# A change to a kernel

A Trainium2 kernel in raw Bass for eight cores. Each change is traced through the code before it is run; then its result is given, and at the end why.

## The inputs

The reference program's inputs, by name, type and shape, before any split over the cores:

~~~text
x: float32 [32, 128, 128]
ctx_1024: float32 [32, 77, 128]
g_xattn: float32 [2]
g_ffn: float32 [2]
L0_xattn_Wq: float32 [128, 128]
L0_xattn_Wkv: float32 [128, 256]
L0_xattn_Wo: float32 [128, 128]
L0_xattn_bo: float32 [128]
L0_ffn_W_enc: float32 [128, 256]
L0_ffn_b_enc: float32 [256]
L0_ffn_W_s2c: float32 [256, 64]
L0_ffn_b_s2c: float32 [64]
L0_ffn_Wr: float32 [64, 8]
L0_ffn_br: float32 [8]
L0_ffn_W1: float32 [8, 64, 128]
L0_ffn_b1: float32 [8, 128]
L0_ffn_W2: float32 [8, 128, 64]
L0_ffn_b2: float32 [8, 64]
L0_ffn_W_c2s: float32 [64, 256]
L0_ffn_b_c2s: float32 [256]
L0_ffn_W_dec: float32 [256, 128]
L0_ffn_b_dec: float32 [128]
L0_ffn_ln_g: float32 [128]
L0_ffn_ln_b: float32 [128]
L1_xattn_Wq: float32 [128, 128]
L1_xattn_bq: float32 [128]
L1_xattn_Wk: float32 [128, 128]
L1_xattn_bk: float32 [128]
L1_xattn_Wv: float32 [128, 128]
L1_xattn_bv: float32 [128]
L1_ffn_Wg: float32 [8, 128]
L1_ffn_routing_bias: float32 [8]
L1_ffn_W1: float32 [8, 341, 128]
L1_ffn_W2: float32 [8, 341, 128]
L1_ffn_W3: float32 [8, 128, 341]
L1_ffn_Ws1: float32 [341, 128]
L1_ffn_Ws2: float32 [341, 128]
L1_ffn_Ws3: float32 [128, 341]
~~~

## The kernel

This version passes the check below. Parts that the changes do not touch are left out, as marked.

~~~python
from contextlib import ExitStack
import numpy as np
import concourse.bass as bass
from concourse import mybir
CORES = 8
BATCHES, T, S, D = 32, 128, 77, 128
B = BATCHES // CORES
NB = 2
G = B // NB
GT = NB * T
AT, AS = B * T, B * S
HEADS = 16
# ... lines 13 to 17 left out
VP = 3 * (HD + 1)
E0, K0, M0, EH0, H0 = 8, 2, 64, 128, 256
E1, K1, H1 = 8, 4, D * 2 * 4 // 3
CH = -(-(E1 + 1) * H1 // 128)
W1C = CH * 128
GATED = -(-E1 * H1 // 128)
ORDER = [*range(GATED, CH), *range(GATED), *range(CH)]
EPS = 1e-5
ALU = mybir.AluOpType
ACT = mybir.ActivationFunctionType
AX = mybir.AxisListType
F32 = mybir.dt.float32
F32R = mybir.dt.float32r
BF16 = mybir.dt.bfloat16
F16 = mybir.dt.float16
def _columns(parts):
    at, n = {}, 0
    for name, width in parts:
        at[name] = (n, n + width)
        n += width
    return at, n
CC, NC_COLS = _columns((("ident", 128), ("cosq", T), ("sinq", T), ("cosk", S), ("sink", S), ("mask", NQ),
                        ("tri", E0 * E0)))
WA, NA_COLS = _columns((("q", D), ("qp", D), ("k", D), ("kp", D), ("v", D), ("o", D)))
WS, NS_COLS = _columns((("w1", E0 * EH0), ("w2", E0 * 2 * M0), ("c2s", H0), ("b2", 2 * M0)))
# ... lines 43 to 54 stand in the diff
class Signal:
    def __init__(self, sem, per):
        self.sem, self.per = sem, per
    def upto(self, g, k=None):
        return g * self.per + (self.per if k is None else k)
class Norm:
    def __init__(self, signal, sb, name, groups, n, tile, *stages):
        self.n, self.tile = n, tile
        self.stats = sb(f"{name}_stats", [128, groups * n, 6])
        self.mv = sb(f"{name}_mv", [128, groups * n, 2])
        self.work = sb(f"{name}_work", [128, 3, groups * n])
        self.steps = signal(f"{name}_steps", 2 * n + 2)
        self.rows, self.turned, self.full, self.high, self.low = (
            signal(f"{name}_{stage}", n if stage == "rows" else 1) if stage in stages else None
            for stage in ("rows", "turned", "full", "high", "low"))
    def mean(self, g, t):
        return self.mv[:, g * self.n + t, 0:1]
    def inverse(self, g, t):
        return self.work[:, 2, g * self.n + t:g * self.n + t + 1]
    def vector_stat(self, nc, g, t):
        nc.vector.bn_stats(self.stats[:, g * self.n + t, :], self.tile(g, t)).then_inc(self.steps.sem, 1)
    def vector_moment(self, nc, dve, g, t):
        dve.wait_ge(self.steps.sem, self.steps.upto(g, t + 1))
        nc.vector.bn_aggr(self.mv[:, g * self.n + t, :], self.stats[:, g * self.n + t, :]).then_inc(self.steps.sem, 1)
    def vector_moments(self, nc, dve, g):
# ... lines 80 to 90 left out
    def vector_rows(self, nc, dve, g, out):
        dve.wait_ge(self.steps.sem, self.steps.upto(g))
        for t in range(self.n):
            nc.vector.tensor_scalar(out[:, t, :], self.tile(g, t), self.mean(g, t), self.inverse(g, t),
                                    ALU.subtract, ALU.mult).then_inc(self.rows.sem, 1)
# ... lines 96 to 100 left out
    def scalar_full(self, nc, act, g, bank, out):
        act.wait_ge(self.turned.sem, self.turned.upto(g))
        nc.scalar.copy(out, bank[:, 0:self.n * T]).then_inc(self.full.sem, 1)
    def scalar_high(self, nc, act, g, bank, high):
        act.wait_ge(self.turned.sem, self.turned.upto(g))
        nc.scalar.copy(high, bank[:, 0:self.n * T]).then_inc(self.high.sem, 1)
    def vector_low(self, nc, dve, g, bank, high, low):
        dve.wait_ge(self.high.sem, self.high.upto(g))
        nc.vector.tensor_tensor(low, bank[:, 0:self.n * T], high.bitcast(F32), ALU.subtract).then_inc(self.low.sem, 1)
# ... lines 110 to 119 left out
        last = nc.vector.tensor_scalar(v, t, -0.5, 0.5, ALU.mult, ALU.add)
    elif step == "invert":
        last = nc.vector.reciprocal(v, v)
    elif step == "less":
        last = nc.vector.tensor_scalar(t, v, -1.0, None, ALU.add)
    else:
        last = nc.vector.tensor_tensor(t, t, t, ALU.mult)
    last.then_inc(unfold.sem, 1)
class Router:
# ... lines 129 to 159 left out
    def vector_shift(self, nc, dve, g):
# ... lines 161 to 167 left out
        nc.vector.tensor_tensor(self.d[:, :, :], self.lg[:, :, :], self.wide(self.top), ALU.subtract)\
            .then_inc(self.steps.sem, 1)
    def scalar_exp(self, nc, act, g):
        act.wait_ge(self.steps.sem, self.steps.upto(g, 2))
        if self.by_tanh:
            nc.scalar.activation(self.ex[:, :, :], self.d[:, :, :], ACT.Tanh, scale=TANH_SCALE).then_inc(self.exp.sem, 1)
# ... lines 174 to 178 left out
    def vector_step(self, nc, dve, g, i):
# ... lines 180 to 215 left out
        else:
            n = self.n
            dve.wait_ge(self.steps.sem, self.steps.upto(g, 8))
            nc.vector.tensor_tensor(self.parts[:, :, n:n + E0].bitcast(F32R), self.d[:, :, :], self.parts[:, :, 0:E0],
                                    ALU.subtract).then_inc(self.steps.sem, 1)
# ... lines 221 to 225 left out
    def scalar_keep(self, nc, act, g, bank, out):
        act.wait_ge(self.turned.sem, self.turned.upto(g))
        nc.scalar.copy(out, bank[:, 0:GT]).then_inc(self.ready.sem, 1)
def split_product(nc, out, w_high, w_low, m_high, m_low, start, stop):
    nc.tensor.matmul(out, w_low, m_high, start=start, stop=False)
    nc.tensor.matmul(out, w_high, m_low, start=False, stop=False)
    return nc.tensor.matmul(out, w_high, m_high, start=False, stop=stop)
TURN_LAG = 2
TAIL = 5
ROUTER_STEPS = {21: (0, 6), 22: (6, 10), 23: (10, 13)}
DOWN_LAG = 3
def build(nc, x_d, ctxt_d, gates_d, wa_d, rows_d, const_d, ws_d, wf_d, wl_d, sel0_d, sel1_d, w1_d, w2_d, w3_d, out_d):
    with ExitStack() as ctx:
        def sb(name, shape, dt=F32):
            return ctx.enter_context(nc.sbuf_tensor(name, shape, dt))
        def signal(name, per=1):
            return Signal(ctx.enter_context(nc.semaphore(name)), per)
        x = sb("x", [T, B, D])
        ctxt = sb("ctxt", [D, AS])
        const = sb("const", [128, NC_COLS])
        g_raw = sb("g_raw", [128, 4])
        tg = sb("tg", [128, 4])
        rows_in = sb("rows_in", [128, 2 * D])
        one_row = sb("one_row", [128, T])
        wf = sb("wf", [128, NF_COLS])
        wl = sb("wl", [128, NL_COLS])
# ... lines 252 to 257 stand in the diff
        exponent = sb("exponent", [128, B])
        sel0 = sb("sel0", [128, E0 * 128], F32R)
        banks = [ctx.enter_context(nc.psum_tensor(f"bank_{n}", [128, 512], F32)) for n in range(8)]
        def cc(name):
            a, b = CC[name]
            return const[:, a:b]
        def wcol(name, i=0, n=None, rows=128):
            a, b = WF[name]
            return wf[0:rows, a:b] if n is None else wf[0:rows, a + i * n:a + (i + 1) * n]
        def lcol(name):
            a, b = WL[name]
            return wl[:, a:b]
        def ws_parts(name, i, n=128):
            a = WK[name][0] + i * n
            return wsh[:, a:a + n], wsl[:, a:a + n]
        ident = cc("ident")
        const_in, x_in, wa_in, ctx_in = (signal(f"{n}_in", 16) for n in ("const", "x", "wa", "ctx"))
# ... lines 275 to 281 stand in the diff
        gate_tanh = signal("gate_tanh")
        zeroed = signal("zeroed")
        exponent_set = signal("exponent_set")
        sel0_zeroed, parts_zeroed, sel1_zeroed, rows_zeroed = (
            signal("sel0_zeroed"), signal("parts_zeroed", 2), signal("sel1_zeroed"), signal("rows_zeroed", 2))
        idle_ready = signal("idle_ready")
        half_b = sb("half_b", [128, 4])
        gl = sb("gl", [128, 2, D])
        f_xn = sb("f_xn", [T, G, NB, D])
        f_xt = sb("f_xt", [D, G, GT])
        te, tm = sb("te", [128, 2, GT]), sb("tm", [128, 2, GT])
        half_w = sb("half_w", [128, 2 * 2 * M0 + 2 * D])
        ones = sb("ones", [128, 128])
        idle = sb("idle", [128, 512], BF16)
        c_bias, dec_row = sb("c_bias", [128, 1]), sb("dec_row", [128, D])
# ... lines 297 to 303 stand in the diff
        d_norm = Norm(signal, sb, "d_norm", G, NB, lambda g, t: bank_dec[g][:, t * D:(t + 1) * D])
        router0 = Router(signal, sb, "router0", K0, cc("tri"), ident, 0, False)
        halves, gl_ready = signal("halves", 2), signal("gl_ready")
        bias_made, bias_ready = signal("bias_made"), signal("bias_ready", 2)
        enc_made, enc_tanh = signal("enc_made"), signal("enc_tanh", 2)
# ... lines 309 to 315 stand in the diff
        top, tot = sb("top", [T, NB]), sb("tot", [T, NB])
        xh1, xl1 = sb("xh1", [D, G, GT], F32R), sb("xl1", [D, G, GT], F32R)
        gt1 = sb("gt1", [128, G, GT], F32R)
        a_norm = Norm(signal, sb, "a_norm", G, NB, lambda g, t: x[:, g * NB + t, :], "rows", "turned", "full")
        b_norm = Norm(signal, sb, "b_norm", G, NB, lambda g, t: x[:, g * NB + t, :], "rows", "turned", "full", "high",
                      "low")
        router1 = Router(signal, sb, "router1", K1, cc("tri"), ident, 1, True)
        small_ready = signal("small_ready", 4)
        k1_made, k1_ready, v1_made, v1_ready = (signal(n) for n in ("k1_made", "k1_ready", "v1_made", "v1_ready"))
        q1_made, q1_ready, s_made, s_top, ss1_ready, ex1_ready, ex1_tanh = (
            signal(n) for n in ("q1_made", "q1_ready", "s_made", "s_top", "ss1_ready", "ex1_ready", "ex1_tanh"))
        ex1_halved, ex1_inverse, ex1_unfold = (signal(n) for n in ("ex1_halved", "ex1_inverse", "ex1_unfold"))
        tot_steps, p_turned, pt_ready, o_made, a_bias = (
            signal("tot_steps", 3), signal("p_turned"), signal("pt_ready"), signal("o_made"), signal("a_bias"))
        a_done, l1_made = signal("a_done", NB), signal("l1_made")
        h1_made, h2_made, gate_made, si_ready, ab_ready, ag_ready, down_made = (
            signal(n, CH) for n in ("h1_made", "h2_made", "gate_made", "si_ready", "ab_ready", "ag_ready", "down_made"))
        w3_in = [signal(f"w3_in_{i}", 16) for i in range(PARTS)]
        od_ready, od_turned, x_out, stored = signal("od_ready"), signal("od_turned"), signal("x_out"), signal("stored", 16)
        a0_norm = Norm(signal, sb, "a0_norm", 1, B, lambda g, t: x[:, t, :], "rows")
        x_turned, xt_ready = signal("x_turned"), signal("xt_ready")
        k_made, kcs, kf_ready, kb_ready = signal("k_made", 2), signal("kcs", 2), signal("kf_ready"), signal("kb_ready", NQ - 1)
        kb_last = signal("kb_last")
        v_made, v_part, v_rest, v_third = signal("v_made"), signal("v_part", 2), signal("v_rest"), signal("v_third")
        q_made, qcs = signal("q_made", 2), signal("qcs", 2)
# ... lines 341 to 349 left out
        with ExitStack() as a0:
            def sb0(name, shape, dt=F32):
                return a0.enter_context(nc.sbuf_tensor("a0_" + name, shape, dt))
# ... lines 353 to 355 left out
            qc = sb0("qc", [D, AT])
            qz = sb0("qz", [D, QUADS, AT])
            kc, ks, kf = (sb0(n, [D, AS]) for n in ("kc", "ks", "kf"))
            kb = sb0("kb", [D, NQ, B, S])
            vr1 = sb0("vr1", [S, AT])
            vx = sb0("vx", [S, B, HEADS, VP], BF16)
            mx = sb0("mx", [T, 2, NQ])
            ss = sb0("ss", [T, 3, NQ, S])
            p32 = sb0("p32", [S, 2, NQ * T])
            p1, p2 = sb0("p1", [S, 4, NQ * T], F16), sb0("p2", [S, 4, NQ * T], F16)
            rec = sb0("rec", [T, 2, HEADS])
            on = sb0("on", [T, 2, HEADS, HD])
            ot = sb0("ot", [D, 2, T])
        with ExitStack() as l1:
            def sb1(name, shape, dt=F32):
                return l1.enter_context(nc.sbuf_tensor("l1_" + name, shape, dt))
            w3 = sb1("w3", [128, W1C])
            sel1 = sb1("sel1", [128, W1C], F32R)
            od = sb1("od", [D, GT])
            a_xn, b_xn = sb1("a_xn", [T, NB, D]), sb1("b_xn", [T, NB, D])
            a_xt = sb1("a_xt", [D, GT])
            qt, x32 = sb1("qt", [D, GT]), sb1("x32", [D, GT])
            ss1, ex1 = sb1("ss1", [T, NB, S]), sb1("ex1", [T, NB, S])
            pt = sb1("pt", [S, GT])
        high_of = {"ws": wsh, "w1": w1h, "w2": w2h}
        low_of = {"ws": wsl, "w1": w1l, "w2": w2l}
        small, after_w2 = len(SMALL), len(SMALL) + 2 * PARTS
        bank_s, bank_t, bank_o, bank_w, bank_m = banks[0:2], banks[2:4], banks[4:6], banks[6], banks[7]
        bank_z, bank_g, bank_y, bank_c = banks[0:2], banks[2:4], banks[4], banks[5]
        bank_f = [banks[7], banks[6]]
        bank_p, bank_r = banks[7], banks[6]
        bank_q = [banks[4:6], [banks[7], banks[6]]]
        bank_h1, bank_h2, bank_gate, bank_d = banks[0:2], banks[2:4], banks[4], banks[5:7]
        heads = "s (b h c) -> s b h c"
        vx_parts = vx.rearrange("s b h (n c) -> s b h n c", n=3)
        def half(tile, g):
            return tile[:, g * GT:(g + 1) * GT]
        def sums():
            return bank_w[:, T + D:T + D + HEADS * (HD + 1)].rearrange("t (h c) -> t h c", h=HEADS)
        def is_gated(n):
            return ORDER[n] < GATED
        def wait_chunk(engine, n):
            if is_gated(n):
                engine.wait_ge(ag_ready.sem, gate_count(n))
            else:
                engine.wait_ge(ab_ready.sem, n + 1)
        def xh_of(g):
            return x[:, g * NB:(g + 1) * NB, :]
        def piece(tile_of, i):
            name, a, b, to = PIECES[i]
            return tile_of[name][:, to:to + b - a]
        def came(i):
            _, a, b, _ = PIECES[i]
            return ring[:, i % RING, 0:b - a]
        def after_attention0(engine):
            engine.wait_ge(w_done.sem, B)
            engine.wait_ge(x_done.sem, B)
            engine.wait_ge(p2_ready.sem, UNITS)
            engine.wait_ge(ot_ready.sem, B)
        def load_columns(engine, first, last, done):
            a, b = WA[first][0], WA[last][1]
            engine.dma_start(wa[:, a:b], wa_d[:, a:b]).then_inc(done.sem, 16)
        with nc.Block() as block:
            @block.sync
            def _(sp_):
                def load_piece(i):
                    name, a, b, _ = PIECES[i]
                    of = {"ws": ws_d, "w1": w1_d, "w2": w2_d}[name]
                    if i >= RING:
                        sp_.wait_ge(piece_low.sem, i - RING + 1)
                    sp_.dma_start(came(i), of[:, a:b]).then_inc(piece_in[i % RING].sem, 16)
                sp_.dma_start(x[:, :, :], x_d.rearrange("b t d -> t b d")).then_inc(x_in.sem, 16)
                sp_.dma_start(ctxt[:, :], ctxt_d).then_inc(ctx_in.sem, 16)
                load_columns(sp_, "k", "kp", wk_in)
                sp_.dma_start(const[:, :], const_d).then_inc(const_in.sem, 16)
                load_columns(sp_, "q", "qp", wq_in)
                load_columns(sp_, "v", "o", wa_in)
                sp_.wait_ge(wq_in.sem, 16)
                sp_.dma_start(wf[:, :], wf_d).then_inc(wf_in.sem, 16)
                sp_.dma_start(wl[:, :], wl_d).then_inc(wl_in.sem, 16)
                sp_.dma_start(g_raw[:, :], gates_d).then_inc(small_in.sem, 16)
                sp_.wait_ge(rows_zeroed.sem, 2)
                sp_.dma_start(rows_in[0:1, :], rows_d).then_inc(small_in.sem, 16)
# ... lines 439 to 444 stand in the diff
                for i in PART_ORDER:
                    own = slice(i * W1C // PARTS, (i + 1) * W1C // PARTS)
                    sp_.dma_start(w3[:, own], w3_d[:, own]).then_inc(w3_in[i].sem, 16)
                for g in range(G):
                    sp_.wait_ge(x_out.sem, g + 1)
                    sp_.dma_start(out_d[g * NB:(g + 1) * NB].rearrange("b t d -> t b d"), xh_of(g))\
                        .then_inc(stored.sem, 16)
                sp_.wait_ge(stored.sem, 16 * G)
            @block.gpsimd
            def _(pool):
                def second_part(u):
                    pool.wait_ge(p1_ready.sem, u + 1)
                    if u >= 4:
                        pool.wait_ge(pv_done.sem, u - 3)
                    nc.gpsimd.tensor_tensor(p2[:, u % 4, :], p32[:, u % 2, :], p1[:, u % 4, :], ALU.subtract)\
                        .then_inc(p2_ready.sem, 1)
                def piece_low_(i):
                    pool.wait_ge(piece_high.sem, i + 1)
                    nc.gpsimd.tensor_tensor(piece(low_of, i), came(i), piece(high_of, i).bitcast(F32), ALU.subtract)\
                        .then_inc(piece_low.sem, 1)
                def ffn_bias(g):
                    pool.wait_ge(gl_ready.sem, 1)
                    pool.wait_ge(f_norm.rows.sem, f_norm.rows.upto(g))
                    nc.gpsimd.tensor_tensor(xh_of(g), xh_of(g), gl[:, 1:2, :].to_broadcast([T, NB, D]), ALU.add)\
                        .then_inc(f_bias.sem, 1)
# ... lines 470 to 493 left out
                nc.gpsimd.tensor_tensor(vx_parts[:, :, :, 2, 0:HD], vr1.rearrange(heads, b=B, h=HEADS),
                                        vx_parts[:, :, :, 1, 0:HD], ALU.subtract).then_inc(v_third.sem, 1)
# ... lines 496 to 533 left out
            def _(act):
# ... lines 535 to 542 left out
                def turned(b):
                    act.wait_ge(on_turned.sem, b + 1)
                    nc.scalar.copy(ot[:, b % 2, :], bank_w[:, 0:T]).then_inc(ot_ready.sem, 1)
                def piece_high_(i):
                    act.wait_ge(piece_in[i % RING].sem, 16 * (i // RING + 1))
                    nc.scalar.copy(piece(high_of, i), came(i)).then_inc(piece_high.sem, 1)
                def front_turned(g):
                    f_norm.scalar_full(nc, act, g, bank_f[g], f_xt[:, g, :])
                def front_tanh(g):
# ... lines 552 to 555 left out
                        act.wait_ge(c_made.sem, g)
                    for i in range(2):
                        nc.scalar.activation(te[:, i, :], bank_f[g][:, i * GT:(i + 1) * GT], ACT.Tanh,
                                             bias=half_b[:, i:i + 1], scale=0.5).then_inc(enc_tanh.sem, 1)
                def front_input(g):
                    act.wait_ge(c_made.sem, g + 1)
                    if g == 0:
                        act.wait_ge(bias_ready.sem, 2)
                    if g:
                        act.wait_ge(l_made.sem, g)
                        act.wait_ge(c_ready.sem, g)
                    nc.scalar.activation(c32[:, :], bank_f[g][:, 0:GT], ACT.Identity, bias=c_bias[:, :])\
                        .then_inc(c_full.sem, 1)
                def front_high(g):
                    act.wait_ge(c_made.sem, g + 1)
                    nc.scalar.activation(cs[:, g, :], bank_f[g][:, 0:GT], ACT.Identity, bias=c_bias[:, :])\
                        .then_inc(c_high.sem, 1)
                def front_keep(g):
                    router0.scalar_keep(nc, act, g, bank_f[g], gt0[:, g, :])
                def relu(n):
                    act.wait_ge(z_made.sem, n + 1)
                    if n >= 2:
                        act.wait_ge(hp_ready.sem, n - 1)
                    nc.scalar.activation(r[:, n % 2, :], bank_z[n % 2][:, 0:GT], ACT.Relu, bias=wcol("b1", n % E0, 1))\
                        .then_inc(r_ready.sem, 1)
# ... lines 581 to 593 stand in the diff
                    if g:
                        act.wait_ge(q1_made.sem, g)
                    a_norm.scalar_full(nc, act, g, bank_p, a_xt[:, :])
                def a_queries(g):
                    act.wait_ge(q1_made.sem, g + 1)
                    if g == 0:
                        act.wait_ge(small_ready.sem, 4)
                    if g:
                        act.wait_ge(s_made.sem, g)
                    nc.scalar.activation(qt[:, :], bank_p[:, 0:GT], ACT.Identity, bias=bqs[:, :], scale=D ** -0.5)\
                        .then_inc(q1_ready.sem, 1)
                def a_exps(g):
                    act.wait_ge(ss1_ready.sem, g + 1)
                    if g:
                        act.wait_ge(p_turned.sem, g)
                        act.wait_ge(tot_steps.sem, tot_steps.upto(g - 1, 1))
                    if g:
                        nc.scalar.activation(ex1[:, :, :], ss1[:, :, :], ACT.Tanh, scale=TANH_SCALE)\
                            .then_inc(ex1_tanh.sem, 1)
                    else:
                        nc.scalar.activation(ex1[:, :, :], ss1[:, :, :], ACT.Exp).then_inc(ex1_ready.sem, 1)
                def a_turned(g):
                    act.wait_ge(p_turned.sem, g + 1)
                    if g:
                        act.wait_ge(o_made.sem, g)
                    nc.scalar.copy(pt[:, :], bank_r[0:S, 0:GT]).then_inc(pt_ready.sem, 1)
# ... lines 620 to 631 left out
                def output(g):
# ... lines 633 to 635 left out
                    nc.scalar.copy(od[:, :], bank_d[g][:, 0:GT]).then_inc(od_ready.sem, 1)
                def queries_turned(g):
                    act.wait_ge(x_turned.sem, g + 1)
                    nc.scalar.copy(half(xt, g), [bank_m, bank_t[0]][g][:, 0:GT])\
# ... lines 640 to 649 left out
                nc.scalar.copy(vx_parts[:, :, :, 0, 0:HD], bank_w[0:S, :].rearrange(heads, b=B, h=HEADS))\
                    .then_inc(v_part.sem, 1)
                act.wait_ge(v_rest.sem, 1)
                nc.scalar.copy(vx_parts[:, :, :, 1, 0:HD], vr1.rearrange(heads, b=B, h=HEADS)).then_inc(v_part.sem, 1)
                for u in range(UNITS):
                    exps(u)
                    if u == 2:
                        act.wait_ge(small_in.sem, 32)
                        nc.scalar.activation(tg[:, :], g_raw[:, :], ACT.Tanh).then_inc(gate_tanh.sem, 1)
# ... lines 659 to 667 left out
                    if u == 6:
# ... lines 669 to 671 left out
                        nc.scalar.copy(dec_row[:, :], bank_m[:, 2:2 + D]).then_inc(bias_ready.sem, 1)
# ... lines 673 to 681 left out
                nc.scalar.copy(v1[:, :], bank_s[1][0:S, :]).then_inc(v1_ready.sem, 1)
# ... lines 683 to 748 left out
            def _(dve):
# ... lines 750 to 761 left out
                def shift(u):
# ... lines 763 to 765 left out
                    nc.vector.tensor_tensor(ss[:, u % 3, :, :], scores_of(u),
                                            mx[:, u % 2, :].rearrange("t (j o) -> t j o", o=1).to_broadcast([T, NQ, S]),
                                            ALU.subtract).then_inc(ss_ready.sem, 1)
# ... lines 769 to 778 left out
                        dve.wait_ge(on_turned.sem, b - 1)
                    nc.vector.tensor_tensor(on[:, b % 2, :, :], sums()[:, :, 0:HD],
                                            rec[:, b % 2, :].rearrange("t (h o) -> t h o", o=1)
                                            .to_broadcast([T, HEADS, HD]), ALU.mult).then_inc(on_ready.sem, 1)
                def residual0(b):
                    dve.wait_ge(w_done.sem, b + 1)
                    nc.vector.scalar_tensor_tensor(out=x[:, b, :], in0=bank_w[:, T:T + D], scalar=tg[:, 0:1],
                                                   in1=x[:, b, :], op0=ALU.mult, op1=ALU.add).then_inc(x_done.sem, 1)
                def front_norm(g):
                    dve.wait_ge(x_done.sem, NB * (g + 1))
                    f_norm.vector_moments(nc, dve, g)
                def front_rows(g):
                    f_norm.vector_rows(nc, dve, g, f_xn[:, g, :, :])
                def front_input_low(g):
                    dve.wait_ge(c_full.sem, g + 1)
                    dve.wait_ge(c_high.sem, g + 1)
                    low = cs[M0:128, g, :]
                    nc.vector.tensor_tensor(low, c32[M0:128, :], low.bitcast(F32), ALU.subtract).then_inc(c_ready.sem, 1)
                def front_logits(g):
                    dve.wait_ge(l_made.sem, g + 1)
                    router0.vector_logits(nc, dve, g, bank_f[g], wcol("br"))
                    router0.vector_shift(nc, dve, g)
                def gated0(n):
                    dve.wait_ge(r_ready.sem, n + 1)
                    dve.wait_ge(g_made.sem, n + 1)
                    if n >= 3:
# ... lines 805 to 814 stand in the diff
                        dve.wait_ge(f_done.sem, f_done.upto(g - 1))
                    dve.wait_ge(d_norm.steps.sem, d_norm.steps.upto(g, NB + t + 1))
                    nc.vector.scalar_tensor_tensor(out=dn[:, t, :], in0=bank_dec[g][:, t * D:(t + 1) * D],
                                                   scalar=d_norm.mean(g, t), in1=gl[:, 0, :], op0=ALU.subtract,
                                                   op1=ALU.mult).then_inc(dn_ready.sem, 1)
                def tail_add(g):
                    dve.wait_ge(d_norm.steps.sem, d_norm.steps.upto(g))
                    dve.wait_ge(dn_ready.sem, dn_ready.upto(g))
                    dve.wait_ge(f_bias.sem, g + 1)
                    for t in range(NB):
                        nc.vector.scalar_tensor_tensor(out=x[:, g * NB + t, :], in0=dn[:, t, :],
                                                       scalar=d_norm.inverse(g, t), in1=x[:, g * NB + t, :],
                                                       op0=ALU.mult, op1=ALU.add).then_inc(f_done.sem, 1)
                def a_norm_(g):
                    dve.wait_ge(f_done.sem, f_done.upto(g))
                    a_norm.vector_moments(nc, dve, g)
                def a_rows(g):
                    if g:
                        dve.wait_ge(a_norm.turned.sem, g)
                    a_norm.vector_rows(nc, dve, g, a_xn[:, :, :])
                def a_shift(g):
                    scores = bank_p[:, 0:NB * S].rearrange("t (b s) -> t b s", b=NB)
                    dve.wait_ge(s_made.sem, g + 1)
                    nc.vector.tensor_reduce(top[:, :], scores, AX.X, ALU.max).then_inc(s_top.sem, 1)
                    dve.wait_ge(s_top.sem, g + 1)
                    if g:
                        dve.wait_ge(ex1_ready.sem, g)
                    nc.vector.tensor_tensor(ss1[:, :, :], scores,
                                            top.rearrange("t (b o) -> t b o", o=1).to_broadcast([T, NB, S]),
                                            ALU.subtract).then_inc(ss1_ready.sem, 1)
# ... lines 845 to 915 left out
                def rows0(t):
                    nc.vector.tensor_scalar(xn[:, t, :], x[:, t, :], a0_norm.mean(0, t), a0_norm.inverse(0, t),
                                            ALU.subtract, ALU.mult).then_inc(a0_norm.rows.sem, 1)
# ... lines 919 to 955 left out
                for u in range(UNITS):
# ... lines 957 to 960 left out
                    if u == 0:
                        dve.wait_ge(v_part.sem, 1)
                        nc.vector.tensor_tensor(vr1.rearrange(heads, b=B, h=HEADS),
                                                bank_w[0:S, :].rearrange(heads, b=B, h=HEADS),
                                                vx_parts[:, :, :, 0, 0:HD], ALU.subtract).then_inc(v_rest.sem, 1)
# ... lines 966 to 972 left out
                        if u // QUADS == 2:
                            dve.wait_ge(gate_tanh.sem, 1)
                        residual0(u // QUADS - 2)
                        if u // QUADS == 3:
                            front_norm(0)
                    if u == 2 * QUADS + 1:
                        dve.wait_ge(wl_in.sem, 16)
                        dve.wait_ge(parts_zeroed.sem, 2)
                        nc.vector.memset(router1.parts[:, :, E1:E1 + 1], 1.0).then_inc(small_ready.sem, 1)
                        nc.vector.memset(router1.parts[:, :, 2 * E1 + 1:2 * E1 + 2], 0.0).then_inc(small_ready.sem, 1)
                        nc.vector.tensor_scalar(bqs[:, :], lcol("bq"), D ** -0.5, None, ALU.mult)\
                            .then_inc(small_ready.sem, 1)
                        dve.wait_ge(gate_tanh.sem, 1)
                        nc.vector.tensor_scalar(bvt[:, :], lcol("bv"), tg[:, 1:2], None, ALU.mult)\
                            .then_inc(small_ready.sem, 1)
                front_rows(0)
                output(B - 2)
                residual0(B - 2)
                output(B - 1)
                front_logits(0)
                front_input_low(0)
                router0.vector_gates(nc, dve, 0)
                residual0(B - 1)
                front_norm(1)
                for e in range(E0):
# ... lines 998 to 1004 stand in the diff
                    tail_centre(0, t)
                tail_add(0)
                a_norm_(0)
                front_input_low(1)
                front_logits(1)
                after_attention0(dve)
                a_rows(0)
                router0.vector_gates(nc, dve, 1)
                a_shift(0)
                gated0(E0)
                a_totals(0)
                gated0(E0 + 1)
                gated0(E0 + 2)
                a_residual(0)
                b_norm_(0)
                gated0(E0 + 3)
                gated0(E0 + 4)
                b_rows(0)
# ... lines 1023 to 1029 stand in the diff
                    if 2 <= n < G * CH - 1:
                        gated1(n - 2)
                    if n == 11:
                        a_invert(1)
                    router_steps = router1.plan[slice(*ROUTER_STEPS.get(n, (0, 0)))]
                    for k in router_steps[:1]:
                        router1.vector_step(nc, dve, 1, k)
                    product(n)
                    if n == G * CH - 2:
                        gated1(n - 1)
                    if n == 0:
                        for k in router1.plan[1:6]:
                            router1.vector_step(nc, dve, 0, k)
                    if n == 1:
                        for k in router1.plan[6:]:
                            router1.vector_step(nc, dve, 0, k)
                    if n == 2:
                        dve.wait_ge(d_made.sem, G)
                        d_norm.vector_moments(nc, dve, 1)
                        for t in range(NB):
                            tail_centre(1, t)
                    if n == 3:
                        tail_add(1)
                        a_norm_(1)
                    if n == 6:
                        a_rows(1)
# ... lines 1056 to 1080 left out
            def _(pe):
                def keep_warm(bank, n):
                    for _ in range(n):
                        nc.tensor.matmul(bank[:, :], idle[:, 0:128], idle[:, :], start=True, stop=True)
# ... lines 1085 to 1180 left out
                def hidden(n):
# ... lines 1182 to 1191 left out
                    high, low = ws_parts("w1", e)
                    nc.tensor.matmul(bank_z[n % 2][:, 0:GT], low, cs[:, g, :], start=True, stop=False)
                    nc.tensor.matmul(bank_z[n % 2][:, 0:GT], high, cs[:, g, :], start=False, stop=True)\
                        .then_inc(z_made.sem, 1)
                def spread_gate0(n):
                    g, e = divmod(n, E0)
                    if n == 0:
                        pe.wait_ge(sel0_in.sem, 16)
                    if e == 0:
                        pe.wait_ge(router0.ready.sem, g + 1)
                    if n >= 2:
                        pe.wait_ge(hp_ready.sem, n - 1)
                    nc.tensor.matmul(bank_g[n % 2][:, 0:GT], sel0[:, e * 128:(e + 1) * 128], gt0[:, g, :], start=True,
                                     stop=True).then_inc(g_made.sem, 1)
                def expert_out(n):
                    g, e = divmod(n, E0)
                    if e == 0:
                        if g == 0:
                            pe.wait_ge(piece_low.sem, small)
                            pe.wait_ge(we2_in.sem, 16)
                        if g:
                            pe.wait_ge(ys_ready.sem, g)
                        high, low = ws_parts("b2", 0)
                        nc.tensor.matmul(bank_y[:, 0:GT], low, gt0[:, g, :], start=True, stop=False)
                        nc.tensor.matmul(bank_y[:, 0:GT], high, gt0[:, g, :], start=False, stop=False)
                    pe.wait_ge(hp_ready.sem, n + 1)
                    nc.tensor.matmul(bank_y[:, 0:GT], we2[:, e * 2 * M0:(e + 1) * 2 * M0], hp[:, n % 3, :], start=False,
# ... lines 1219 to 1229 stand in the diff
                    else:
                        pe.wait_ge(router1.logits.sem, 1)
                    for t in range(NB):
                        nc.tensor.matmul(bank_dec[g][:, t * D:(t + 1) * D], one_row[:, :], dec_row[:, :], start=t == 0,
                                         stop=False, skip_group_check=True)
                def tail_decode(g):
                    for i in range(2):
                        pe.wait_ge(m_tanh.sem, m_tanh.upto(g, i + 1))
                        for t in range(NB):
                            last = nc.tensor.matmul(bank_dec[g][:, t * D:(t + 1) * D], tm[:, i, t * T:(t + 1) * T],
                                                    half_weights("dec", i), start=False, stop=i == 1 and t == NB - 1,
                                                    skip_group_check=True)
                    last.then_inc(d_made.sem, 1)
                def a_turn(g):
                    pe.wait_ge(dn_ready.sem, dn_ready.upto(g))
                    a_norm.tensor_turn(nc, pe, g, bank_p, a_xn, ident)
                def a_queries(g):
                    pe.wait_ge(a_norm.full.sem, g + 1)
                    nc.tensor.matmul(bank_p[:, 0:GT], lcol("q"), a_xt[:, :], start=True, stop=True)\
                        .then_inc(q1_made.sem, 1)
                def a_scores(g):
                    pe.wait_ge(q1_ready.sem, g + 1)
                    if g:
                        pe.wait_ge(router1.logits.sem, g)
                    for t in range(NB):
# ... lines 1255 to 1285 left out
                def b_gates(g):
                    pe.wait_ge(b_norm.low.sem, g + 1)
                    router1.tensor_turn(nc, pe, g, bank_r)
                def w_of(high, low, c):
                    return high[:, c * 128:(c + 1) * 128], low[:, c * 128:(c + 1) * 128]
                def up(n):
                    g, c = n // CH, ORDER[n]
                    if n % CH == 0:
                        pe.wait_ge(b_norm.low.sem, g + 1)
# ... lines 1295 to 1312 left out
                def spread_gate1(n):
# ... lines 1314 to 1316 left out
                    if c == 0:
                        if g == 0:
                            pe.wait_ge(sel1_in.sem, 16)
                            pe.wait_ge(ys_ready.sem, G)
# ... lines 1321 to 1344 left out
                keep_warm(bank_t[1], 12)
# ... lines 1346 to 1363 left out
                keep_warm(bank_t[1], 2)
# ... lines 1365 to 1373 left out
                keep_warm(bank_t[1], 2)
# ... lines 1375 to 1394 left out
                keep_warm(bank_s[1], 1)
# ... lines 1396 to 1400 left out
                weigh(UNITS - 2)
                front_input(0)
                weigh(UNITS - 1)
                values()
                front_logits(0)
                out_turn(B - 1)
                hidden(0)
                keep_warm(bank_t[0], 2)
                out_project(B - 1)
                hidden(1)
                keep_warm(bank_t[0], 4)
                front_gates(0)
                keep_warm(bank_t[0], 1)
                spread_gate0(0)
                spread_gate0(1)
                for e in range(2, E0):
                    if e == 4:
                        front_turn(1)
                    if e == 6:
                        front_encode(1)
                    hidden(e)
                    spread_gate0(e)
                    expert_out(e - 2)
                for n in range(E0 - 2, E0):
                    expert_out(n)
                front_input(1)
                tail_spikes(0)
                tail_decode_rows(0)
                keep_warm(bank_y, 2)
                tail_decode(0)
                front_logits(1)
                keep_warm(bank_y, 8)
                hidden(E0)
                hidden(E0 + 1)
                a_turn(0)
                keep_warm(bank_y, 1)
                a_queries(0)
                keep_warm(bank_y, 2)
                a_scores(0)
                front_gates(1)
                keep_warm(bank_y, 1)
                for e in range(2):
                    spread_gate0(E0 + e)
                for e in range(2, E0):
                    hidden(E0 + e)
                    spread_gate0(E0 + e)
                    if e == 3:
                        a_turn_weights(0)
                    expert_out(E0 + e - 2)
                    if e == 4:
                        a_attend(0)
                b_turn(0)
                for n in range(E0 - 2, E0):
                    expert_out(E0 + n)
                b_logits(0)
                tail_spikes(1)
                for n in range(G * CH):
# ... lines 1458 to 1525 left out
def _weights(i):
# ... lines 1527 to 1532 left out
    ws = _pack(WS, NS_COLS, {
        "w1": twice(np.transpose(i["L0_ffn_W1"], (1, 0, 2)).reshape(M0, E0 * EH0), 0),
        "w2": twice(np.transpose(i["L0_ffn_W2"], (1, 0, 2)), 2),
        "c2s": twice(i["L0_ffn_W_c2s"], 0), "b2": twice(twice(i["L0_ffn_b2"], 1), 0)})
    wf = _pack(WF, NF_COLS, {
        "enc": i["L0_ffn_W_enc"],
        "s2c": twice(i["L0_ffn_W_s2c"].reshape(2, 128, M0).transpose(1, 0, 2), 2), "wr": i["L0_ffn_Wr"],
# ... lines 1540 to 1548 left out
    w1, w2 = np.zeros((128, W1C), np.float32), np.zeros((128, W1C), np.float32)
    w1[:, :n] = np.concatenate([i["L1_ffn_W1"].reshape(-1, D), i["L1_ffn_Ws1"]]).T
# ... lines 1551 to 1553 left out
    return {
# ... lines 1555 to 1557 left out
        "wf": wf, "wl": wl, "sel0": sel0, "sel1": sel1, "w1": w1, "w2": w2,
# ... lines 1559 to 1565 left out
    for core in range(CORES):
# ... lines 1567 to 1575 left out
~~~

## The check

Each version is built for the chip and then run in the instruction-level simulator with its race detector on. The run must end, and the outputs must be finite and agree with the reference within bounds. A version can fail by a data race, a semaphore race, a deadlock, NaN or inf, wrong values, a read of memory that it has not written, or a refusal by the build. The simulator fills memory that was never written with NaN and refuses most reads of bytes that still belong to an earlier tile. The race detector takes semaphore waits and drains, with what follows from them, as order. Queue order serves between TensorE's matmuls and transposes, except in the row-tile case below; on another engine it does not order a compute instruction's write after an earlier compute instruction's read, whatever the distance. It also counts as data races, when nothing orders them, two engines on one PSUM bank and 32-partition quadrant, reads included; two matmuls from different row tiles of one tiling mode into one bank and quadrant; and two Pool instructions in which different Q7 cores both read or both write the same 16 partitions, the cores being counted from each operand's start partition. A wait on an engine's compute instruction covers its earlier compute instructions. Most reads of SBUF or PSUM bytes last written under another tensor's name are refused, padding included.

## Change 1, to the kernel above

~~~diff
--- before.py
+++ after.py
@@ -43,12 +43,12 @@
 WF, NF_COLS = _columns((("enc", H0), ("s2c", 2 * 2 * M0), ("dec", 2 * D), ("wr", E0), ("b_enc", 2), ("b_c2s", 2), ("b_s2c", 1),
                         ("b1", E0), ("br", E0), ("ln_g", D), ("ln_b", D)))
 WL, NL_COLS = _columns((("q", D), ("k", D), ("v", D), ("bq", 1), ("bk", 1), ("bv", D), ("wg", E1), ("rb", E1)))
-WK, NK_COLS = _columns((("w1", E0 * EH0), ("c2s", H0), ("b2", 2 * M0)))
+WK, NK_COLS = _columns((("w1", E0 * EH0), ("b2", 2 * M0)))
 RING = 8
 PARTS = 4
 PART_ORDER = (PARTS - 1, *range(PARTS - 1))
 SMALL = [("ws", at[0], at[1], to) for at, to in (
-    ((0, 512), 0), ((512, 1024), 512), ((WS["c2s"][0], NS_COLS), WK["c2s"][0]))]
+    ((0, 512), 0), ((512, 1024), 512), ((WS["b2"][0], NS_COLS), WK["b2"][0]))]
 PIECES = SMALL + [(w, i * W1C // PARTS, (i + 1) * W1C // PARTS, i * W1C // PARTS) for i in PART_ORDER
                   for w in ("w1", "w2")]
 PIECE = max(b - a for _, a, b, _ in PIECES)
@@ -252,6 +252,7 @@
         ring = sb("ring", [128, RING, PIECE])
         wsh, wsl = sb("wsh", [128, NK_COLS], F32R), sb("wsl", [128, NK_COLS], F32R)
         we2 = sb("we2", [128, E0 * 2 * M0])
+        wc2s = sb("wc2s", [M0, H0])
         w1h, w1l = sb("w1h", [128, W1C], F32R), sb("w1l", [128, W1C], F32R)
         w2h, w2l = sb("w2h", [128, W1C], F32R), sb("w2l", [128, W1C], F32R)
         table = sb("table", [128, 1])
@@ -275,7 +276,7 @@
         wk_in, wq_in = signal("wk_in", 16), signal("wq_in", 16)
         small_in = signal("small_in", 32)
         wf_in, wl_in, sel0_in, sel1_in = (signal(f"{n}_in", 16) for n in ("wf", "wl", "sel0", "sel1"))
-        we2_in = signal("we2_in", 16)
+        we2_in, wc2s_in = signal("we2_in", 16), signal("wc2s_in", 16)
         piece_in = [signal(f"piece_in_{i}", 16) for i in range(RING)]
         piece_high = signal("piece_high")
         piece_low = signal("piece_low")
@@ -297,7 +298,7 @@
         c32 = sb("c32", [128, GT])
         cs = sb("cs", [128, G, GT], F32R)
         gt0 = sb("gt0", [128, G, GT], F32R)
-        ys = sb("ys", [128, GT], F32R)
+        ys = sb("ys", [M0, GT])
         dn = sb("dn", [T, NB, D])
         f_norm = Norm(signal, sb, "f_norm", G, NB, lambda g, t: x[:, g * NB + t, :], "rows", "turned", "full")
         bank_dec = [banks[7], banks[7]]
@@ -309,7 +310,7 @@
         c_made, c_full, c_high, c_ready, l_made = (signal(n) for n in ("c_made", "c_full", "c_high", "c_ready", "l_made"))
         z_made, g_made, r_ready, hp_ready, y_made = (
             signal(n, E0) for n in ("z_made", "g_made", "r_ready", "hp_ready", "y_made"))
-        ys_high, ys_ready, m_made, d_made = (signal(n) for n in ("ys_high", "ys_ready", "m_made", "d_made"))
+        ys_ready, m_made, d_made = signal("ys_ready"), signal("m_made", 2), signal("d_made")
         m_tanh, dn_ready, f_bias, f_done = signal("m_tanh", 2), signal("dn_ready", NB), signal("f_bias"), signal("f_done", NB)
         bqs, bvt = sb("bqs", [128, 1]), sb("bvt", [128, D])
         kt, v1 = sb("kt", [D, AS]), sb("v1", [S, AT])
@@ -439,6 +440,7 @@
                 load_piece(0)
                 load_piece(1)
                 sp_.dma_start(we2[:, :], ws_d[:, WS["w2"][0]:WS["w2"][1]]).then_inc(we2_in.sem, 16)
+                sp_.dma_start(wc2s[:, :], ws_d[0:M0, WS["c2s"][0]:WS["c2s"][1]]).then_inc(wc2s_in.sem, 16)
                 for i in range(2, len(PIECES)):
                     load_piece(i)
                 after_attention0(sp_)
@@ -581,13 +583,13 @@
                 def tail_high(g):
                     act.wait_ge(y_made.sem, y_made.upto(g))
                     if g:
-                        act.wait_ge(m_made.sem, g)
-                    nc.scalar.copy(ys[:, :], bank_y[:, 0:GT]).then_inc(ys_high.sem, 1)
+                        act.wait_ge(m_made.sem, m_made.upto(g - 1))
+                    nc.scalar.copy(ys[:, :], bank_y[0:M0, 0:GT]).then_inc(ys_ready.sem, 1)
                 def tail_tanh(g):
-                    act.wait_ge(m_made.sem, g + 1)
                     if g:
                         act.wait_ge(d_made.sem, g)
                     for i in range(2):
+                        act.wait_ge(m_made.sem, m_made.upto(g, i + 1))
                         nc.scalar.activation(tm[:, i, :], bank_c[:, i * GT:(i + 1) * GT], ACT.Tanh,
                                              bias=half_b[:, 2 + i:3 + i], scale=0.5).then_inc(m_tanh.sem, 1)
                 def a_turned_rows(g):
@@ -805,10 +807,6 @@
                         dve.wait_ge(y_made.sem, n - 2)
                     nc.vector.tensor_tensor(hp[:, n % 3, :], bank_g[n % 2][:, 0:GT], r[:, n % 2, :], ALU.mult)\
                         .then_inc(hp_ready.sem, 1)
-                def tail_low(g):
-                    dve.wait_ge(ys_high.sem, g + 1)
-                    nc.vector.tensor_tensor(ys[M0:128, :], bank_y[M0:128, 0:GT], ys[M0:128, :].bitcast(F32), ALU.subtract)\
-                        .then_inc(ys_ready.sem, 1)
                 def tail_centre(g, t):
                     dve.wait_ge(gl_ready.sem, 1)
                     if g:
@@ -998,7 +996,7 @@
                     gated0(e)
                     if e == 1:
                         front_rows(1)
-                tail_low(0)
+                dve.wait_ge(ys_ready.sem, 1)
                 dve.wait_ge(d_made.sem, 1)
                 d_norm.vector_moments(nc, dve, 0)
                 for t in range(NB):
@@ -1023,7 +1021,7 @@
                 for e in range(5, E0):
                     gated0(E0 + e)
                 b_low(0)
-                tail_low(1)
+                dve.wait_ge(y_made.sem, y_made.upto(1))
                 b_logits(0)
                 router1.vector_step(nc, dve, 0, router1.plan[0])
                 for n in range(G * CH):
@@ -1219,11 +1217,11 @@
                                      stop=e == E0 - 1).then_inc(y_made.sem, 1)
                 def tail_spikes(g):
                     pe.wait_ge(ys_ready.sem, g + 1)
+                    if g == 0:
+                        pe.wait_ge(wc2s_in.sem, 16)
                     for i in range(2):
-                        high, low = ws_parts("c2s", i)
-                        nc.tensor.matmul(bank_c[:, i * GT:(i + 1) * GT], low, ys[:, :], start=True, stop=False)
-                        last = nc.tensor.matmul(bank_c[:, i * GT:(i + 1) * GT], high, ys[:, :], start=False, stop=True)
-                    last.then_inc(m_made.sem, 1)
+                        nc.tensor.matmul(bank_c[:, i * GT:(i + 1) * GT], wc2s[:, i * 128:(i + 1) * 128], ys[:, :],
+                                         start=True, stop=True).then_inc(m_made.sem, 1)
                 def tail_decode_rows(g):
                     if g == 0:
                         pe.wait_ge(router0.ready.sem, 1)
~~~

### Trace

1. The hunks in order, with B=4, NB=2, G=2, GT=256, E0=8, M0=64, H0=256.
 - Constants: `WK` loses "c2s"; the third `SMALL` piece starts at `WS["b2"][0]`.
 - New SBUF tensor `wc2s` [64, 256], fp32.
 - New semaphore `wc2s_in`.
 - `ys` goes from [128, GT] F32R to [64, GT] fp32.
 - `ys_high` is removed; `m_made` now has per=2.
 - Sync queue: one more DMA, `ws_d[0:M0, c2s]` into `wc2s`.
 - ACT `tail_high`: waits `m_made.upto(g - 1)`, copies `bank_y[0:M0]`, increments `ys_ready`. ACT `tail_tanh`: the `m_made` wait moves into the loop over i.
 - DVE: `tail_low` is removed; its calls become waits on `ys_ready` 1 and `y_made.upto(1)`.
 - PE `tail_spikes`: one fp32 matmul per i into `bank_c` (banks[5]), each incrementing `m_made`.

2. Columns. `WS` gives w1 0..1024, w2 1024..2048, c2s 2048..2304, b2 2304..2432. `WK` is now w1 0..1024, b2 1024..1152. The third piece is (2304, 2432) to 1024, 128 wide, filling `wsh`/`wsl` to their new end. `ws_parts("b2", 0)` reads 1024..1152, which that piece writes. The expert bias waits `piece_low` at `small`, still 3. `PIECE` is the largest width: W1C = 24*128 = 3072, and 3072/4 = 768, so the ring keeps its size. Does any printed line still use `ws_parts("c2s", ...)`? Only the removed lines in `tail_spikes` did. Closed.

3. Space and semaphores. `wsh` and `wsl` lose 256 fp32 columns each, 2048 bytes per partition; `wc2s` adds 1024; `ys` keeps 1024 per partition. The total falls. One semaphore is added and one removed.

4. Contents. The packing is `twice(i["L0_ffn_W_c2s"], 0)`, so rows 0:64 of c2s hold one full copy of the weights. "w2" and "b2" are doubled on their output columns, so `bank_y` partitions 0:64 hold one full copy of y. The old code used the second copy for the low part; a full fp32 ys times a full fp32 wc2s needs only the first. Values agree.

5. Operand legality in `tail_spikes`. Stationary `wc2s[:, i*128:(i+1)*128]` is [64, 128] and moving `ys` is [64, 256]; both are fp32 and start at partition 0. The output is [128, 256] fp32: columns 0..256 for i=0 and 256..512 for i=1 of one bank, ending at byte 2048. Both matmuls sit in the same row tile, so no row-tile conflict arises between them. The second `start=True` clears written-bits across the bank, but nothing accumulates onto i=0 afterwards, and the PSUM page of the Trainium skill states that bits, not data, are cleared. Legal.

6. `wc2s` first read. The sync DMA increments `wc2s_in` by 16, and PE has `pe.wait_ge(wc2s_in.sem, 16)` at g == 0 before the first matmul. It is written once, so g=1 is covered too.

7. `ys` hand-over. ACT waits `y_made.upto(g)` (8, then 16), copies `bank_y[0:M0, 0:GT]` and increments `ys_ready` to 1, then 2. PE waits `ys_ready` g+1. For the overwrite at g=1, ACT waits `m_made.upto(0)` = 0+2 = 2, which is both matmuls of g=0. Reuse of `bank_y`: `expert_out` at g=1 waits `ys_ready` 1, and `spread_gate1` waits `ys_ready` G=2. ACT is now the only reader in this stage, so those waits suffice for it.

8. DVE replacements. `ys_ready` 1 is reached without help from DVE beyond the first eight `gated0` calls, which precede it. `y_made.upto(1)` is 16; `expert_out(15)` needs `hp_ready` 16, and `for e in range(5, E0): gated0(E0 + e)` issues those before the wait. PE's `b_turn(0)` stands before the last two `expert_out` calls; DVE's `b_rows(0)` comes earlier still. No cycle appears.

9. `m_made` and `bank_c`. Previously a single increment hung on `last`, after every write to banks[5]. Now the printed lines are `nc.tensor.matmul(bank_c[:, i * GT:(i + 1) * GT], ...).then_inc(m_made.sem, 1)` on PE, and on ACT `act.wait_ge(m_made.sem, m_made.upto(g, i + 1))` followed by the tanh on `bank_c[:, i * GT:(i + 1) * GT]`.
 By hand, g=0:
 - PE matmul i=0 writes columns 0..256 of banks[5], partitions 0..127; `m_made` becomes 1.
 - ACT, i=0, waits for `upto(0, 1)` = 1, then reads columns 0..256 of banks[5] on all four quadrants.
 - PE matmul i=1 writes columns 256..512 of banks[5] on all four quadrants; `m_made` becomes 2.
 Is the ACT read ordered with the second matmul? PE has no wait between its two matmuls, so the second does not wait for the tanh. ACT's wait of 1 covers only matmul i=0 and earlier PE work.

10. Could some earlier ACT wait, in the left-out call order, cover matmul i=1 at g=0? It would need an increment from matmul i=1 or a later PE instruction. After `tail_spikes(0)` PE runs `tail_decode_rows(0)` and `keep_warm(bank_y, 2)`, whose printed matmuls carry no increment, and then `tail_decode(0)`, which begins with `pe.wait_ge(m_tanh.sem, m_tanh.upto(g, i + 1))`, that is, with the very tanh in question. No PE signal past matmul i=1 can therefore arrive before tanh i=0. The only signal that would do is `m_made` at 2; `tail_high(1)` waits for it, but that function also waits `y_made` 16. PE's first g=1 `expert_out` comes after `tail_decode(0)` in program order, so `y_made` cannot reach 16 before the tanh. The pair is unordered on every schedule.

11. Do the disjoint columns save it? The PSUM page of the Trainium skill says a TensorE write and a ScalarE read on one bank and quadrant collide even at different columns, and that guarding is by bank and quadrant. The check counts such a pair as a data race, reads included. The suspicion of step 9 stands.

12. At g=1, ACT waits `upto(1, 1)` = 3 and PE again puts no wait before matmul i=1. The ACT calls there are in left-out lines; the g=0 case already decides.

13. Weighing. Columns, values, space, `wc2s` and the DVE waits close. The one fault is the finer `m_made`: ACT's first tanh half reads banks[5] while PE may write that bank's other half with no order between them. It is not a build matter, it leaves no wait unmet, and it does not change which bytes are read. The forecast is a data race, reported as a PSUM bank conflict between the second `tail_spikes` matmul and the first `tail_tanh` activation at g=0.

Verdict before the run: it fails with a data race (chance of passing: 4 in 100).

### Result

The version failed with a data race.

~~~text
PsumBankConflict: PSUM bank conflict (core 0): Activation READ(bank_5) and the earlier PE WRITE(bank_5) both use PSUM bank 5, partitions 0-31, and nothing orders them: the earlier instruction is PE instruction #320 and engine Activation is only synchronized with PE instructions through #319.
Prior Instruction I-2030 :  PE Matmult out=[dt.float32@bank_5_set+256:[[512, 128], [1, 256]]] in=[dt.float32@ys_set:[[256, 64], [1, 256]], dt.float32@wc2s_set+128:[[256, 64], [1, 128]]] start_tensor_calc=True stop_tensor_calc=True tile_size=(64, 128) tile_position=(0, 0)  update:S[m_made]++1
Current Instruction I-412 : ACT Activation wait:S[m_made]>=1 out=[dt.float32@tm_set:[[512, 128], [1, 256]]] in=[dt.float32@bank_5_set:[[512, 128], [1, 256]], dt.float32@half_b_set+2:[[4, 128], [1, 1]], 0.5, 0] func=ActivationFunctionType.Tanh  update:S[m_tanh]++1
~~~

## Trying a fix

Step 9 found this: PE #320, the i=1 `tail_spikes` matmul at `bank_5_set+256`, is unordered with the first tanh, whose wait `m_made>=1` covers PE only through #319. Both tanh halves at each g must wait for `m_made.upto(g)`; no other printed place has this slip.

~~~diff
--- before.py
+++ after.py
@@ -590,5 +590,5 @@
                         act.wait_ge(d_made.sem, g)
                     for i in range(2):
-                        act.wait_ge(m_made.sem, m_made.upto(g, i + 1))
+                        act.wait_ge(m_made.sem, m_made.upto(g))
                         nc.scalar.activation(tm[:, i, :], bank_c[:, i * GT:(i + 1) * GT], ACT.Tanh,
                                              bias=half_b[:, 2 + i:3 + i], scale=0.5).then_inc(m_tanh.sem, 1)
~~~

The tanh waits become 2 at g=0 and 4 at g=1, counts that both matmuls supply before PE waits on `m_tanh`, so bank 5 is ordered without a cycle. Space and semaphore counts stay the same. The remaining risk is a left-out line that relied on the removed `ys_high` wait of DVE, since the second replacement waits for `y_made` only. A pass is likely. Chance of passing: 85 in 100.

The patched version passed the check.

The pass confirms that waiting for the full `m_made` count orders bank 5 at both g, and that no left-out line needed DVE's old `ys_high` wait; the patched version was not run on a chip. It cures the fault and gives up the first tanh's overlap with matmul i=1. "Both tanh halves at each g must wait" is too strong: at g=0 a PE wait on the first half's `m_tanh` between the matmuls would order the pair too.

## Why change 1 failed

The rule is that two engines on one PSUM bank and quadrant must be ordered, even at disjoint columns; it comes from the check's terms and the Trainium skill's PSUM page. Before the change, one increment on `last` covered all four matmuls, two to each half, so neither tanh could start while PE still had a write to make in that bank.

A chip would be exposed too (not run): the page reports a TensorE write overlapping a ScalarE read on one bank and quadrant as `PSUM_COLLISION`, status 1004, mostly with wrong read data, when the two coincide in time.

The trace in hindsight. The trace's forecast was right, by the true cause. Steps 9, 10 and 11 decided it, and they hold.

Recounting upholds `PIECE` 768, the b2 columns 2304..2432, the 2048 bytes per partition saved in `wsh` and `wsl` together (1024 in each), and the `m_made` counts 1, 2 and 3. Step 10 asks about an ACT call order that stands in left-out lines, but its argument uses printed PE order and waits and does not need them. Step 12 leaves g=1 open because its ACT calls are left out; the failing run stopped at g=0, and the patched version passed with a wait of 4 there. The legality claims of step 5 fit the printed instruction, tile (64, 128) at (0, 0).

To carry over. When a semaphore that counted a group of matmuls is split so that a reader can start after the first, check whether the remaining matmuls write the same PSUM bank and quadrants; disjoint columns do not separate them.
